# Two causal attention layers, each with a gated MLP, over 2048 tokens

A Trainium2 kernel in Tile, and a series of changes to it. Each change is traced through the code, then its result is given.

The kernel runs two attention layers, the first with rotary angles and four key-value heads, and a dequantised gated MLP after each, over four blocks of 512 tokens. Work is written as lists of Python steps: `weave` places side steps (row maxima of the next unit, preparation of the next block, output projection) among the main score-and-value steps of a unit `(b, g)`. Scores use three double-bank `ps_s` slots, value sums use the one `ps_av` slot, and the transposes and projections done beside them share the one `ps_m` slot. `manual_schedule` keeps the listed engines in the order of the code, while tile dependencies supply the waits between engines. A tile's slot is free for the next tile of its tag once the last reader of the earlier one is done.

## The inputs

The reference program's inputs, by name, type and shape:

~~~text
L0_attn_a_x: float32 [1, 2048, 256]
L0_attn_a_Wq: float32 [256, 256]
L0_attn_a_bq: float32 [256]
L0_attn_a_Wk: float32 [64, 256]
L0_attn_a_bk: float32 [64]
L0_attn_a_Wv: float32 [64, 256]
L0_attn_a_bv: float32 [64]
L0_attn_a_Wo: float32 [256, 256]
L0_attn_a_bo: float32 [256]
L0_attn_b_Wq: float32 [256, 256]
L0_attn_b_Wk: float32 [256, 256]
L0_attn_b_Wv: float32 [256, 256]
L0_attn_b_Wo: float32 [256, 256]
L0_ffn_gate_W_packed: int32 [2048, 128]
L0_ffn_gate_scales: float32 [2048, 8]
L0_ffn_up_W_packed: int32 [2048, 128]
L0_ffn_up_scales: float32 [2048, 8]
L0_ffn_down_W_packed: int32 [256, 1024]
L0_ffn_down_scales: float32 [256, 64]
~~~

## The kernel

This version passes the check below.

~~~python
from contextlib import ExitStack
import concourse.bass as bass
import concourse.tile as tile
from concourse import mybir
from concourse._compat import with_exitstack
from concourse.masks import make_identity
F32 = mybir.dt.float32
F32R = mybir.dt.float32r
BF16 = mybir.dt.bfloat16
U8 = mybir.dt.uint8
U32 = mybir.dt.uint32
I32 = mybir.dt.int32
FP8 = mybir.dt.float8e4
AF = mybir.ActivationFunctionType
ALU = mybir.AluOpType
AX = mybir.AxisListType
PSUM = bass.MemoryType.PSUM
P = 128
S = 2048
D = 256
NH = 16
HD = 16
NKV = 4
NG = NH // 4
MLP = 2048
NFC = MLP // P
TB = 512
NB = S // TB
NT = TB // P
EPS = 1e-5
NEG = -(2.0 ** 127)
QK_SCALE = HD ** -0.5
GELU_A = 0.044715
GELU_C = 0.7978845608028654
VW = HD + 1
V_PAD = 32 - VW
def weave(main, side, rest=0):
    done = 0
    for n, step in enumerate(main):
        first, *second = step if isinstance(step, tuple) else (step,)
        first()
        want = min(len(side), -(-(n + 1) * len(side) // max(1, len(main) - rest)))
        while done < want:
            side[done]()
            done += 1
        for f in second:
            f()
    while done < len(side):
        side[done]()
        done += 1
def blend(a, b):
    keyed = [((n + 0.5) / len(a), 0, n, f) for n, f in enumerate(a)]
    keyed += [((n + 0.5) / len(b), 1, n, f) for n, f in enumerate(b)]
    return [f for *_, f in sorted(keyed, key=lambda k: k[:3])]
def cut(steps, n):
    while 0 < n < len(steps) and getattr(steps[n - 1], "open", False):
        n += 1
    return steps[:n], steps[n:]
def holding(f):
    f.open = True
    return f
@with_exitstack
def tile_hybrid_layers(
    ctx: ExitStack,
    tc: tile.TileContext,
    x: bass.AP,
    wq_a: bass.AP,
    wk_a: bass.AP,
    wv_a: bass.AP,
    wo_a: bass.AP,
    bq: bass.AP,
    bk: bass.AP,
    bv: bass.AP,
    bo: bass.AP,
    wq_b: bass.AP,
    wk_b: bass.AP,
    wv_b: bass.AP,
    wo_b: bass.AP,
    gate_p: bass.AP,
    gate_s: bass.AP,
    up_p: bass.AP,
    up_s: bass.AP,
    down_p: bass.AP,
    down_s: bass.AP,
    rope_cos: bass.AP,
    rope_sin: bass.AP,
    out: bass.AP,
):
    nc = tc.nc
    engines = mybir.EngineType
    ctx.enter_context(
        tc.manual_schedule(
            engines={engines.PE, engines.DVE, engines.Activation, engines.Pool, engines.SP}
        )
    )
    const = ctx.enter_context(tc.tile_pool(name="const", bufs=1))
    small = ctx.enter_context(tc.tile_pool(name="small", bufs=2))
    pre = ctx.enter_context(tc.tile_pool(name="pre", bufs=1))
    psum = ctx.enter_context(tc.tile_pool(name="psum", bufs=1, space=PSUM))
    dram = ctx.enter_context(tc.tile_pool(name="dram", bufs=1, space=bass.MemoryType.DRAM))
    def ps_s():
        return psum.tile([P, 2, 512], F32, tag="s", name="ps_s", bufs=3)
    def ps_av():
        return psum.tile([P, 512], F32, tag="av", name="ps_av")
    def ps_m():
        return psum.tile([P, 512], F32, tag="m", name="ps_m")
    xt = [const.tile([P, NT, D], F32, tag=f"x{b}", name=f"x{b}") for b in range(NB)]
    def load_x(b, part=slice(0, NT)):
        own = x[b * TB : (b + 1) * TB, :].rearrange("(t p) d -> p t d", p=P)
        nc.sync.dma_start(out=xt[b][:, part], in_=own[:, part])
    def load_w(parts, tag, pool, by):
        width = sum(w.shape[1] for w in parts)
        t = pool.tile([P, 2, width], F32, tag=tag, name=tag)
        at = 0
        for w in parts:
            n = w.shape[1]
            by.dma_start(
                out=t[:, :, at : at + n], in_=w.rearrange("(c p) n -> p c n", p=P)
            )
            at += n
        return t
    first_w = ctx.enter_context(ExitStack())
    once = first_w.enter_context(tc.tile_pool(name="once", bufs=1))
    cos_t = once.tile([P, S // P, HD], F32, tag="cos", name="cos_t")
    sin_t = once.tile([P, S // P, HD], F32, tag="sin", name="sin_t")
    def load_angles(part):
        for t, src in ((cos_t, rope_cos), (sin_t, rope_sin)):
            nc.sync.dma_start(
                out=t[:, part, :], in_=src.rearrange("(t p) d -> p t d", p=P)[:, part]
            )
    for i in range(0, NT, 2):
        load_x(0, slice(i, i + 2))
    load_angles(slice(0, NT))
    bqkv = once.tile([P, D + 2 * 64], F32, tag="bqkv", name="bqkv")
    for src, at in ((bq, 0), (bk, D), (bv, D + 64)):
        n = src.shape[1]
        nc.sync.dma_start(out=bqkv[:, at : at + n], in_=src.broadcast_to([P, n]))
    wqkv_a = load_w([wq_a, wk_a, wv_a], "wqkv_a", once, nc.scalar)
    bo_t = once.tile([P, D], F32, tag="bo", name="bo_t")
    nc.scalar.dma_start(out=bo_t, in_=bo.broadcast_to([P, D]))
    def later_loads():
        for b in range(1, NB):
            load_x(b)
        load_angles(slice(NT, S // P))
        return (
            load_w([wo_a], "wo", pre, nc.sync),
            load_w([wq_b, wk_b, wv_b], "wqkv_b", const, nc.sync),
        )
    neg_half = const.tile([P, NT], F32, tag="neg_half", name="neg_half")
    nc.gpsimd.memset(neg_half, -0.5)
    ident = const.tile([P, P], F32, tag="ident", name="ident")
    make_identity(nc, ident)
    ident_b = const.tile([P, P], BF16, tag="ident_b", name="ident_b")
    nc.vector.tensor_copy(ident_b, ident)
    mask_w = const.tile([P, 2, 2, P], BF16, tag="mask_w", name="mask_w")
    mask_t = const.tile([P, 2, 2, P // 2], BF16, tag="mask_t", name="mask_t")
    sel = const.tile([P, 2, P], BF16, tag="sel", name="sel")
    m_pad = const.tile([P, NT, 2, 64], BF16, tag="m_pad", name="m_pad")
    nrot = D + 64
    w_swap = once.tile([P, 2, nrot], F32, tag="w_swap", name="w_swap")
    b_swap = once.tile([P, nrot], F32, tag="b_swap", name="b_swap")
    bias = once.tile([P, 3, 2], F32, tag="bias", name="bias")
    def swapped_columns():
        for dst, src in (
            (b_swap.unsqueeze(1), bqkv[:, :nrot].unsqueeze(1)), (w_swap, wqkv_a[:, :, :nrot])
        ):
            for to, of in ((0, 1), (1, 0)):
                nc.gpsimd.tensor_copy(
                    dst.rearrange("p c (f two) -> p c f two", two=2)[:, :, :, to],
                    src.rearrange("p c (f two) -> p c f two", two=2)[:, :, :, of],
                )
    def turned_biases():
        pt = ps_av()
        for c in range(3):
            n = min(P, nrot - c * P)
            for k, src in ((0, bqkv), (1, b_swap)):
                nc.tensor.matmul(
                    pt[:n, 2 * c + k : 2 * c + k + 1], lhsT=src[0:1, c * P : c * P + n],
                    rhs=ident[0:1, 0:1], start=True, stop=True,
                )
        nc.vector.tensor_copy(bias[:, :2], pt[:, :4].rearrange("p (c k) -> p c k", k=2))
        nc.vector.tensor_copy(bias[:64, 2], pt[:64, 4:6])
    def masks(pool):
        w_f = pool.tile([64, 2, 2, P], F32, tag="w_f", name="w_f")
        t_f = pool.tile([64, 2, 2, P // 2], F32, tag="t_f", name="t_f")
        nc.gpsimd.memset(w_f, 0.0)
        nc.gpsimd.memset(t_f, 0.0)
        def put(to, fill, compare, base, step, row=1):
            nc.gpsimd.affine_select(
                out=to, in_=to, pattern=[[step, to.shape[1]]], compare_op=compare, fill=fill,
                base=base, channel_multiplier=row,
            )
        def triangles():
            for kind, alone in ((0, 63), (1, 0)):
                for part in range(2):
                    put(t_f[:, kind, part, :], NEG, ALU.is_ge, 0, *((-1,) if kind == 0 else (1, -1)))
                part = 1 - kind
                put(t_f[:, kind, part, :], NEG, ALU.not_equal, -alone, 0)
                if kind == 0:
                    put(w_f[:, 0, 0, :64], 1.0, ALU.not_equal, 0, -1)
                    put(w_f[:, 0, 1, 64:127], 1.0, ALU.not_equal, 0, -1)
                    put(w_f[:, 0, 1, :64], 1.0, ALU.not_equal, -alone, 0)
                else:
                    put(w_f[:, 1, 1, 64:], 1.0, ALU.not_equal, 0, -1)
                    put(w_f[:, 1, 0, 1:64], 1.0, ALU.not_equal, -1, -1)
                    put(w_f[:, 1, 0, 64:], 1.0, ALU.not_equal, -alone, 0)
        def both_halves():
            for to, of in ((mask_w, w_f), (mask_t, t_f)):
                nc.vector.tensor_copy(to[:64], of)
                nc.sync.dma_start(out=to[64:], in_=to[:64])
        def picks():
            sel_f = pool.tile([P, 2, P], F32, tag="sel_f", name="sel_f")
            nc.gpsimd.memset(sel_f, 0.0)
            for p in range(2):
                for r in range(2):
                    for h in range(3):
                        nc.gpsimd.affine_select(
                            out=sel_f[:, p, :], in_=sel_f[:, p, :], pattern=[[0, P]],
                            compare_op=ALU.not_equal, fill=1.0, base=-(64 * r + 3 * p + h),
                            channel_multiplier=1,
                        )
            nc.gpsimd.tensor_copy(sel, sel_f)
            nc.gpsimd.memset(m_pad, 0.0)
        return triangles, both_halves, picks
    wg = const.tile([P, 2, MLP], F32, tag="wg", name="wg")
    wu = const.tile([P, 2, MLP], F32, tag="wu", name="wu")
    wd_kept = dram.tile([P, NFC, D], F32, tag="wd_kept", name="wd_kept")
    def layernorm_steps(xb, held):
        def one(i):
            if i == 0:
                held["sums"] = small.tile([P, NT, 6], F32, tag="stats", name="stats")
                held["mv"] = small.tile([P, NT, 2], F32, tag="mv", name="mv")
            nc.vector.bn_stats(held["sums"][:, i, :], xb[:, i, :])
            nc.vector.bn_aggr(held["mv"][:, i, :], held["sums"][:, i, :])
        def root():
            ve = small.tile([P, NT], F32, tag="ve", name="ve")
            nc.vector.tensor_scalar(ve, held["mv"][:, :, 1], EPS, None, ALU.add)
            rstd = small.tile([P, NT], F32, tag="rstd", name="rstd")
            nc.gpsimd.tensor_tensor(rstd, ve, neg_half, ALU.pow)
            held["stats"] = (held["mv"], rstd)
        return [lambda i=i: one(i) for i in range(NT)] + [root]
    def normed(xb, i, stats):
        mv, rstd = stats
        xn = small.tile([P, D], F32, tag="xn", name="xn", bufs=4)
        nc.vector.tensor_scalar(
            xn, xb[:, i, :], mv[:, i, 0:1], rstd[:, i : i + 1], ALU.subtract, ALU.mult
        )
        return xn
    def new_xnT():
        return pre.tile([P, 2, TB], F32, tag="xnT", name="xnT", bufs=2)
    def dequant_steps(pool):
        def unpack(src, scale, results, done):
            held = {}
            n = TB // 4
            mag, sgn = 0x1C1C1C1C, 0x80808080
            def load():
                q = pool.tile([P, TB], I32, tag="dq_q", name="dq_q")
                nc.sync.dma_start(out=q, in_=src) if len(src.shape) == 2 else nc.sync.dma_start(
                    out=q.rearrange("p (c h) -> p c h", h=D), in_=src
                )
                s = pool.tile([P, TB], F32, tag="dq_s", name="dq_s")
                for r in range(8):
                    rows = s[16 * r : 16 * (r + 1), :]
                    row = scale(r)
                    if len(row.shape) == 3:
                        rows = rows.rearrange("p (c h) -> p c h", h=D)
                    nc.gpsimd.dma_start(out=rows, in_=row.broadcast_to(list(rows.shape)))
                held["q"], held["s"] = q, s
            def lowest():
                b8 = pool.tile([P, TB], U8, tag="dq_b", name="dq_b")
                nc.gpsimd.tensor_copy(
                    b8, held["q"].bitcast(U8).rearrange("p (n k) -> p n k", k=4)[:, :, 0]
                )
                held["w"] = b8.bitcast(U32)
            def move(k):
                w = held["w"]
                t = pool.tile([P, n], U32, tag=f"dq_t{k}", name="dq_t")
                v = pool.tile([P, n], U32, tag=f"dq_v{k}", name="dq_v")
                shift = (ALU.logical_shift_left, ALU.logical_shift_right)[k]
                nc.vector.tensor_scalar(t, w, 2, mag, shift, ALU.bitwise_and)
                if k == 0:
                    nc.vector.tensor_scalar(v, w, 4, sgn, shift, ALU.bitwise_and)
                else:
                    nc.vector.tensor_scalar(v, w, sgn, None, ALU.bitwise_and)
                e = pool.tile([P, n], U32, tag=f"dq_e{k}", name="dq_e")
                nc.vector.tensor_tensor(e, t, v, ALU.bitwise_or)
                held[k] = e
            def scaled(k):
                to = results()[k]
                code, sc = held[k].bitcast(FP8), held["s"]
                if len(to.shape) == 3:
                    code = code.rearrange("p (c h) -> p c h", h=D)
                    sc = sc.rearrange("p (c h) -> p c h", h=D)
                nc.vector.scalar_tensor_tensor(to, code, 64.0, sc, ALU.mult, ALU.mult)
                if k == 1 and done:
                    done()
            return [
                load, lowest, lambda: move(0), lambda: move(1), lambda: scaled(0), lambda: scaled(1)
            ]
        steps = []
        for k in range(MLP // TB):
            cols = slice(k * TB, (k + 1) * TB)
            for src, sc, w in ((gate_p, gate_s, wg), (up_p, up_s, wu)):
                steps += unpack(
                    src[:, cols], lambda r, sc=sc, cols=cols: sc[r : r + 1, cols],
                    lambda w=w, cols=cols: (w[:, 0, cols], w[:, 1, cols]), None,
                )
        d_p = down_p.rearrange("(c p) h -> p c h", p=P)
        d_s = down_s.rearrange("(c r) h -> r c h", r=8)
        for k in range(4):
            cc = slice(2 * k, 2 * k + 2)
            held = {}
            def results(held=held):
                if not held:
                    held["t"] = pool.tile([P, 4, D], F32, tag="dq_d", name="dq_d")
                w = held["t"].rearrange("p (c b) h -> p b c h", b=2)
                return w[:, 0], w[:, 1]
            def done(held=held, k=k):
                nc.sync.dma_start(out=wd_kept[:, 4 * k : 4 * k + 4, :], in_=held["t"])
            steps += unpack(
                d_p[:, cc, :], lambda r, cc=cc: d_s[r : r + 1, cc, :], results, done
            )
        return steps
    class Attention:
        def __init__(self, first, wqkv):
            self.first, self.wqkv = first, wqkv
            self.kvh = NKV if first else NH
            self.npair = NKV if first else NH // 2
            self.krows = self.kvh * HD
            self.kT, self.vv, self.qT, self.mT, self.att = {}, {}, {}, {}, {}
            self.q_d, self.k_d = {}, {}
            self.owed = []
        def place(self, pool, b):
            kvh = self.kvh
            self.kT[b] = pool.tile([P, self.npair, TB], F32R, tag=f"kT{b}", name=f"kT{b}")
            v_b = pool.tile([P, NT, kvh * VW + V_PAD], F32, tag=f"v{b}", name=f"v{b}")
            nc.gpsimd.memset(v_b[:, :, kvh * VW :], 0.0)
            ones = v_b[:, :, : kvh * VW].rearrange("p t (h c) -> p t h c", c=VW)
            nc.gpsimd.memset(ones[:, :, :, HD : HD + 1], 1.0)
            self.vv[b] = v_b
        def prep_steps(self, b, alone=False, load=False):
            first, wqkv, krows = self.first, self.wqkv, self.krows
            xb = xt[b]
            held = {}
            def norm(i):
                held["xn", i] = normed(xb, i, held["stats"])
            def add_bias():
                for i in range(NT):
                    nc.gpsimd.tensor_tensor(xb[:, i, :], xb[:, i, :], bo_t, ALU.add)
            def turn_x(n):
                if n == 0:
                    held["xnT"] = new_xnT()
                    if alone:
                        held["turned"] = ps_s()
                if alone:
                    pt = held["turned"][:, n, :]
                else:
                    pt = ps_m()
                for c in range(2):
                    for i in range(2):
                        nc.tensor.transpose(
                            pt[:, (2 * c + i) * P : (2 * c + i + 1) * P],
                            held["xn", 2 * n + i][:, c * P : (c + 1) * P], ident,
                        )
                nc.scalar.copy(
                    held["xnT"][:, :, 2 * n * P : 2 * (n + 1) * P],
                    pt.rearrange("p (c t) -> p c t", c=2),
                )
            def copies(k):
                if k == 0:
                    held["turns"] = self.wk.tile([P, 2, TB], F32, tag="turns", name="turns", bufs=1)
                table = (cos_t, sin_t)[k][:, b * NT : (b + 1) * NT, :]
                rep = self.wk.tile([P, NT, P // HD, HD], F32, tag="rep", name="rep")
                nc.gpsimd.tensor_copy(
                    rep, table.unsqueeze(2).broadcast_to([P, NT, P // HD, HD])
                )
                held["rep", k] = rep
            def turn_angles(k):
                if k == 0 and alone:
                    held["angles"] = ps_s()
                pt = held["angles"][:, k, :] if alone else ps_m()
                for i in range(NT):
                    nc.tensor.transpose(
                        pt[:, i * P : (i + 1) * P],
                        held["rep", k][:, i].rearrange("p h d -> p (h d)"), ident,
                    )
                nc.scalar.copy(held["turns"][:, k, :], pt)
            def project(pt, w, c, n):
                for kc in range(2):
                    nc.tensor.matmul(
                        pt[:n], lhsT=w[:, kc, c * P : c * P + n], rhs=held["xnT"][:, kc, :],
                        start=(kc == 0), stop=(kc == 1),
                    )
            def room(c, swapped):
                return ps_s()[:, 0, :] if alone else ps_m()
            def rotated(c, n, swapped):
                pt = room(c, swapped)
                project(pt, w_swap if swapped else wqkv, c, n)
                r = self.wk.tile([P, TB], F32, tag=f"r{swapped}", name="r", bufs=1)
                nc.vector.scalar_tensor_tensor(
                    r[:n], pt[:n], bias[:n, c, swapped : swapped + 1],
                    held["turns"][:n, swapped, :], ALU.add, ALU.mult,
                )
                if swapped:
                    by = nc.vector if alone else nc.gpsimd
                    by.tensor_tensor(r[:n], r[:n], held["of"][:n], ALU.add)
                held["of"] = r
            def rotated_pair(c, n):
                pt = ps_s()
                project(pt[:, 0, :], wqkv, c, n)
                project(pt[:, 1, :], w_swap, c, n)
                for swapped in range(2):
                    r = self.wk.tile([P, TB], F32, tag=f"r{swapped}", name="r", bufs=1)
                    nc.vector.scalar_tensor_tensor(
                        r[:n], pt[:n, swapped, :], bias[:n, c, swapped : swapped + 1],
                        held["turns"][:n, swapped, :], ALU.add, ALU.mult,
                    )
                    held["r", swapped] = r
                r = self.wk.tile([P, TB], F32, tag="sum", name="sum", bufs=2)
                nc.vector.tensor_tensor(
                    r[:n], held["r", 0][:n], held["r", 1][:n], ALU.add
                )
                held["of"] = r
            def plain(c, n):
                held["of"] = room(c, 0)
                project(held["of"], wqkv, c, n)
            def high(c, n):
                h = pre.tile([P, TB], F32R, tag="high", name="high", bufs=2)
                nc.scalar.copy(h[:n], held["of"][:n])
                held["high"] = h
            def low(c, n):
                to = dram.tile([2, n, TB], F32, tag=f"h{first}{b}{c}", name="h")
                h = held["high"]
                lo = pre.tile([P, TB], F32R, tag="low", name="low", bufs=2)
                nc.sync.dma_start(out=to[0], in_=h[:n].bitcast(F32))
                nc.vector.tensor_tensor(
                    lo[:n], held["of"][:n], h[:n].bitcast(F32), ALU.subtract
                )
                nc.sync.dma_start(out=to[1], in_=lo[:n].bitcast(F32))
                (self.q_d if c < 2 else self.k_d)[b, c] = to
            def value(n):
                pt = ps_s()[:, 0, :] if alone else ps_m()
                for i in range(2):
                    to = pt[:, i * krows : (i + 1) * krows]
                    t = (2 * n + i) * P
                    for c in range(2):
                        nc.tensor.matmul(
                            to, lhsT=held["xnT"][:, c, t : t + P],
                            rhs=wqkv[:, c, D + krows : D + 2 * krows],
                            start=(c == 0), stop=(c == 1),
                        )
                to = self.vv[b][:, 2 * n : 2 * n + 2, : self.kvh * VW].rearrange(
                    "p t (h c) -> p t h c", c=VW
                )[:, :, :, :HD]
                of = pt[:, : 2 * krows].rearrange("p (t h d) -> p t h d", t=2, d=HD)
                if first:
                    bias_v = bqkv[:, D + krows :].rearrange("p (h d) -> p h d", d=HD)
                    for i in range(2):
                        nc.vector.tensor_tensor(to[:, i], of[:, i], bias_v, ALU.add)
                else:
                    nc.scalar.copy(to, of)
            steps = layernorm_steps(xb, held)
            steps += [lambda k=k: copies(k) for k in range(2)] if first else []
            steps += [lambda i=i: norm(i) for i in range(NT)]
            steps += [lambda k=k: turn_angles(k) for k in range(2)] if first else []
            steps += [lambda: turn_x(0), lambda: turn_x(1)]
            steps += [turned_biases] if first and alone else []
            for c in [*range(2, (D + krows + P - 1) // P), 0, 1]:
                n = min(P, D + krows - c * P)
                if c == 1 and alone:
                    steps += [lambda: value(0), lambda: value(1)]
                if first and alone:
                    steps.append(lambda c=c, n=n: rotated_pair(c, n))
                elif first:
                    steps += [lambda c=c, n=n, s=s: rotated(c, n, s) for s in range(2)]
                else:
                    steps.append(holding(lambda c=c, n=n: plain(c, n)))
                steps += [holding(lambda c=c, n=n: high(c, n)), lambda c=c, n=n: low(c, n)]
                if c >= 2:
                    steps.append(lambda c=c: self.load_k(b, c))
                elif c == 0 and load:
                    steps += [lambda g=g: self.load_q(b, g) for g in range(2)]
            steps += [] if alone else [lambda: value(0), lambda: value(1)]
            return steps + ([add_bias] if first else [])
        def load_k(self, b, c):
            p0 = 4 * (c - 2)
            for r in range(2):
                for half in range(2):
                    of = self.k_d[b, c][half]
                    if self.first:
                        src = of.rearrange("(h d) t -> d h t", d=HD)
                    else:
                        src = of.rearrange("(h r d) t -> r d h t", r=2, d=HD)[r]
                    for copy in range(2):
                        row = 64 * r + 32 * copy + 16 * half
                        nc.gpsimd.dma_start(
                            out=self.kT[b][row : row + HD, p0 : p0 + 4, :].bitcast(F32), in_=src
                        )
        def load_q(self, b, g):
            to = self.qpool.tile([P, 2, TB], F32R, tag="qT", name="qT", bufs=3)
            rows = slice(64 * (g % 2), 64 * (g % 2) + 64)
            for half in range(2):
                src = self.q_d[b, g // 2][half, rows].rearrange("(h r d) t -> r d h t", r=2, d=HD)
                for r in range(2):
                    for copy in range(2):
                        row = 64 * r + 32 * half + 16 * copy
                        nc.sync.dma_start(out=to[row : row + HD].bitcast(F32), in_=src[r])
            self.qT[b, g] = to
        def key_rows(self, c, g, p, r, at):
            return self.kT[c][64 * r : 64 * r + 64, g if self.first else 2 * g + p, at]
        @staticmethod
        def add_mask(pt, kind, at):
            for part in range(2):
                to = slice(at + 64 * part, at + 64 * part + 64)
                for r in range(2):
                    rows = slice(64 * r, 64 * r + 64)
                    nc.tensor.matmul(
                        pt[:, r, to], lhsT=mask_w[rows, kind, part, :],
                        rhs=mask_t[rows, kind, part, :], start=False, stop=(part == 1),
                    )
        def settle(self, kind=None):
            due = [f for k, f in self.owed if kind in (None, k)]
            if due:
                due, self.owed = self.owed, []
                for _, f in due:
                    f()
        def max_steps(self, b, g):
            held = {}
            def scores(i, c, p):
                if not held:
                    held["mx"] = self.wk.tile([P, NT, 4, NB], F32, tag="mx", name="mx")
                w = TB if c < b else (i + 1) * P
                self.settle("max")
                pt = ps_s()
                for r in range(2):
                    nc.tensor.matmul(
                        pt[:, r, :w],
                        lhsT=self.qT[b, g][64 * r : 64 * r + 64, p, i * P : (i + 1) * P],
                        rhs=self.key_rows(c, g, p, r, slice(0, w)),
                        start=True, stop=(c < b),
                    )
                def masked():
                    self.add_mask(pt, 0, w - P)
                    reduced()
                def reduced():
                    nc.vector.tensor_reduce(
                        held["mx"][:, i, 2 * p : 2 * p + 2, c], pt[:, :, :w], AX.X, ALU.max
                    )
                if c == b:
                    self.owed.append(("max", masked))
                else:
                    reduced()
            def gather():
                self.settle()
                nm = self.wk.tile([P, NT, 4], F32, tag="nm", name="nm")
                nc.vector.tensor_reduce(
                    nm, held["mx"][:, :, :, : b + 1], AX.X, ALU.max, negate=True
                )
                to = m_pad[:, :, :, :6].rearrange("q t r (p s) -> q t p r s", s=3)
                rest = nm.rearrange("q t (p r) -> q t p r", r=2)
                nc.vector.tensor_copy(to[:, :, :, :, 0], rest)
                less = self.wk.tile([P, NT, 2, 2], F32, tag="rest", name="rest")
                nc.vector.tensor_tensor(less, rest, to[:, :, :, :, 0], ALU.subtract)
                nc.vector.tensor_copy(to[:, :, :, :, 1], less)
                nc.vector.tensor_tensor(
                    to[:, :, :, :, 2], less, to[:, :, :, :, 1], ALU.subtract
                )
            def turn():
                pt = ps_m()
                for i in range(NT):
                    nc.tensor.matmul(
                        pt[:, i * P : (i + 1) * P],
                        lhsT=m_pad[:, i].rearrange("p r c -> p (r c)"), rhs=ident_b,
                        start=True, stop=True,
                    )
                self.mT[b, g] = self.wk.tile([P, TB], BF16, tag="mT", name="mT")
                nc.scalar.copy(self.mT[b, g], pt)
            tiles = [(i, b) for i in reversed(range(NT))]
            tiles += [(i, c) for c in range(b) for i in range(NT)]
            steps = [lambda i=i, c=c, p=p: scores(i, c, p) for i, c in tiles for p in range(2)]
            return steps + [gather], turn
        def value_steps(self, b, g):
            order = [*range(NT * b, NT * (b + 1)), *range(NT * b)]
            held = {"pending": []}
            def values(half):
                self.settle()
                kt, q0, es_ = held["pending"][0]
                few = TB - q0 <= TB // 2
                if half == 1:
                    held["pending"].pop(0)
                    if few:
                        return
                elif kt == order[0]:
                    held["av"] = ps_av()
                own = slice(q0, TB) if few else slice(*((q0, TB // 2), (TB // 2, TB))[half])
                for j in range(4):
                    h = g if self.first else 4 * g + j
                    nc.tensor.matmul(
                        held["av"][32 * j : 32 * j + 32, own],
                        lhsT=self.vv[kt // NT][:, kt % NT, h * VW : h * VW + 32],
                        rhs=es_[j // 2][:, j % 2, own],
                        start=(kt == order[0] and half == 0), stop=(kt == order[-1] and (few or half == 1)),
                    )
            def pair(kt, p):
                q0 = max(0, kt - NT * b) * P
                diagonal = kt >= NT * b
                keys = slice((kt % NT) * P, (kt % NT + 1) * P)
                self.settle()
                pt = ps_s()
                for r in range(2):
                    nc.tensor.matmul(
                        pt[:, r, q0:], lhsT=sel[64 * r : 64 * r + 64, p, :],
                        rhs=self.mT[b, g][64 * r : 64 * r + 64, q0:], start=True, stop=False,
                    )
                for r in range(2):
                    nc.tensor.matmul(
                        pt[:, r, q0:], lhsT=self.key_rows(kt // NT, g, p, r, keys),
                        rhs=self.qT[b, g][64 * r : 64 * r + 64, p, q0:],
                        start=False, stop=not diagonal,
                    )
                e = self.wk.tile([P, 2, TB], F32, tag="e", name="e", bufs=4)
                def masked():
                    self.add_mask(pt, 1, q0)
                    exponentials()
                def exponentials():
                    nc.scalar.activation(e[:, :, q0:], pt[:, :, q0:], AF.Exp, scale=QK_SCALE)
                if diagonal:
                    self.owed.append(("exp", masked))
                else:
                    exponentials()
                if p == 0:
                    held["es"] = [e]
                else:
                    held["pending"].append((kt, q0, held["es"] + [e]))
            def end():
                values(0)
                values(1)
                o = pre.tile([P, TB], F32, tag="o", name="o")
                nc.scalar.copy(o, held["av"])
                held["o"] = o
            def divide():
                o = held["o"]
                pt = ps_m()
                for i in range(NT):
                    nc.tensor.transpose(
                        pt[:, i * P : (i + 1) * P], o[:, i * P : (i + 1) * P], ident
                    )
                heads = pt.rearrange("p (t j c) -> p t j c", t=NT, c=32)
                rec = small.tile([P, NT, 4], F32, tag="rec", name="rec")
                nc.vector.reciprocal(rec, heads[:, :, :, HD])
                if g == 0:
                    self.att[b] = pre.tile([P, NT, NG, 4, HD], F32, tag="att", name="att")
                nc.vector.tensor_tensor(
                    self.att[b][:, :, g], heads[:, :, :, :HD],
                    rec.unsqueeze(3).broadcast_to([P, NT, 4, HD]), ALU.mult,
                )
            steps = []
            for kt in order:
                for p in range(2):
                    scored = lambda kt=kt, p=p: pair(kt, p)
                    steps.append(scored if kt == order[0] else (scored, lambda p=p: values(p)))
            return steps, end, divide
        def out_steps(self, b):
            held = {}
            def turn(n):
                pt = ps_m()
                for i in range(2):
                    flat = self.att[b][:, 2 * n + i].rearrange("p g j c -> p (g j c)")
                    for c in range(2):
                        nc.tensor.transpose(
                            pt[:, (2 * i + c) * P : (2 * i + c + 1) * P],
                            flat[:, c * P : (c + 1) * P], ident,
                        )
                aT = pre.tile([P, 2, 2, P], F32, tag="aT", name="aT")
                nc.scalar.copy(aT, pt.rearrange("p (i c t) -> p i c t", i=2, c=2))
                held[n] = aT
            def project(n):
                po = ps_m()
                for i in range(2):
                    for c in range(2):
                        nc.tensor.matmul(
                            po[:, i * D : (i + 1) * D], lhsT=held[n][:, i, c, :],
                            rhs=self.wo[:, c, :], start=(c == 0), stop=(c == 1),
                        )
                to = xt[b][:, 2 * n : 2 * n + 2, :]
                nc.vector.tensor_tensor(
                    to, po.rearrange("p (i d) -> p i d", i=2), to, ALU.add
                )
            return [lambda n=n, f=f: f(n) for n in range(2) for f in (turn, project)]
        def run(self, extra, beside):
            units = [(b, g) for b in range(NB) for g in range(NG)]
            per_unit = -(-len(extra) // (len(units) - NG))
            ending, ahead = [], []
            for n, (b, g) in enumerate(units):
                more = []
                if g == 0 and b > 0:
                    more += self.out_steps(b - 1)
                if g == 0 and b + 1 < NB:
                    ahead = self.prep_steps(b + 1)
                    few = -(-(len(ahead) - (7 if self.first else 5)) // 2)
                if n >= NG:
                    more, extra = more + extra[:per_unit], extra[per_unit:]
                if g < 3:
                    part, ahead = cut(ahead, few)
                    more += part
                if n + 2 < len(units):
                    self.load_q(*units[n + 2])
                maxima, turn = [], None
                if n + 1 < len(units):
                    maxima, turn = self.max_steps(*units[n + 1])
                else:
                    more += beside
                steps, end, divide = self.value_steps(b, g)
                for at, step in zip((0, 2), ending):
                    scored, *summed = steps[at] if isinstance(steps[at], tuple) else (steps[at],)
                    steps[at] = (scored, step, *summed)
                if turn:
                    scored, summed = steps[-1]
                    steps[-1] = (scored, turn, summed)
                first = len(maxima) * 3 // len(steps)
                weave(steps[:3], maxima[:first])
                weave(steps[3:], blend(maxima[first:], more) if maxima else more, rest=3)
                ending = [end, divide]
            end()
            return [divide] + [lambda: None] * 2 + self.out_steps(NB - 1)
    class Mlp:
        def __init__(self, last):
            self.last = last
            self.xnT = {}
        def prep_steps(self, b):
            held = {}
            def norm(i):
                held["xn", i] = normed(xt[b], i, held["stats"])
            def turn(i):
                if i == 0:
                    self.xnT[b] = new_xnT()
                xn = held["xn", i].rearrange("p (f two) -> p two f", two=2)
                pt = ps_m()
                for c in range(2):
                    nc.tensor.transpose(pt[:, c * P : (c + 1) * P], xn[:, c, :], ident)
                nc.scalar.copy(
                    self.xnT[b][:, :, i * P : (i + 1) * P],
                    pt[:, : 2 * P].rearrange("p (c t) -> p c t", c=2),
                )
            return (
                layernorm_steps(xt[b], held) + [lambda i=i: norm(i) for i in range(NT)]
                + [lambda i=i: turn(i) for i in range(NT)]
            )
        def run(self, sides, downs):
            with tc.tile_pool(name="ff", bufs=2, reuse_waits="tile") as ff:
                wd = ff.tile([P, NFC, D], F32, tag="wd", name="wd", bufs=1)
                nc.sync.dma_start(out=wd, in_=wd_kept)
                for b in range(NB):
                    inter = ff.tile([P, NFC, TB], F32, tag="inter", name="inter", bufs=1)
                    def features(fc, b=b, inter=inter):
                        pt = ps_s()
                        for k, w in ((0, wg), (1, wu)):
                            for c in range(2):
                                nc.tensor.matmul(
                                    pt[:, k, :], lhsT=w[:, c, fc * P : (fc + 1) * P],
                                    rhs=self.xnT[b][:, c, :], start=(c == 0), stop=(c == 1),
                                )
                        gate, up = pt[:, 0, :], pt[:, 1, :]
                        t = ff.tile([P, TB], F32, tag="t", name="t", bufs=3)
                        nc.scalar.activation(t, gate, AF.Square)
                        nc.gpsimd.tensor_scalar(t, t, GELU_A, 1.0, ALU.mult, ALU.add)
                        nc.vector.tensor_tensor(t, gate, t, ALU.mult)
                        nc.scalar.activation(t, t, AF.Tanh, scale=GELU_C)
                        nc.vector.scalar_tensor_tensor(t, t, 1.0, gate, ALU.add, ALU.mult)
                        nc.vector.scalar_tensor_tensor(
                            inter[:, fc, :], t, 0.5, up, ALU.mult, ALU.mult
                        )
                    side = list(sides.get(b, []))
                    if b + 1 < NB:
                        side += self.prep_steps(b + 1)
                    weave([lambda fc=fc: features(fc) for fc in range(NFC)], side)
                    def down(i, part, b=b, inter=inter, held={}):
                        if part == 0:
                            held["po"] = ps_m() if i % 2 else ps_av()
                        po = held["po"]
                        for fc in range(4 * part, 4 * part + 4):
                            nc.tensor.matmul(
                                po[:, :D], lhsT=inter[:, fc, i * P : (i + 1) * P],
                                rhs=wd[:, fc, :], start=(fc == 0), stop=(fc == NFC - 1),
                            )
                        if part < 3:
                            return
                        nc.vector.tensor_tensor(
                            xt[b][:, i, :], po[:, :D], xt[b][:, i, :], ALU.add
                        )
                        if self.last:
                            r = (b * NT + i) * P
                            nc.sync.dma_start(out=out[r : r + P, :], in_=xt[b][:, i, :])
                    weave(
                        [lambda i=i, k=k: down(i, k) for i in range(NT) for k in range(NFC // 4)],
                        downs.get(b, []), rest=2,
                    )
    mlps = [Mlp(False), Mlp(True)]
    at = Attention(True, wqkv_a)
    with tc.tile_pool(name="wk1", bufs=2) as wk, tc.tile_pool(name="kv1", bufs=1) as kv:
        at.wk = at.qpool = wk
        with tc.tile_pool(name="init", bufs=1) as pool:
            triangles, both_halves, picks = masks(pool)
            triangles()
            at.place(kv, 0)
            for n, step in enumerate(at.prep_steps(0, alone=True, load=True)):
                step()
                if n == NT:
                    both_halves()
                if n == NT + 2:
                    swapped_columns()
                    picks()
            at.wo, wqkv_b = later_loads()
            for b in range(1, NB):
                at.place(kv, b)
            steps, turn = at.max_steps(0, 0)
            for step in steps + [turn]:
                step()
        with tc.tile_pool(name="dq", bufs=1, reuse_waits="tile") as pool:
            left = at.run(dequant_steps(pool), mlps[0].prep_steps(0))
    first_w.close()
    at = Attention(False, wqkv_b)
    with tc.tile_pool(name="kv20", bufs=1, reuse_waits="tile") as kv0, tc.tile_pool(
        name="wk2", bufs=2, reuse_waits="tile"
    ) as wk:
        at.qpool, at.wk = kv0, wk
        def place():
            at.place(kv0, 0)
            at.wo = load_w([wo_b], "wo", pre, nc.sync)
        steps, turn = at.max_steps(0, 0)
        mlps[0].run(
            {0: left, 2: [place]}, {2: at.prep_steps(0, alone=True, load=True), 3: steps}
        )
        turn()
        with tc.tile_pool(name="kv2", bufs=1, reuse_waits="tile") as kv:
            for b in range(1, NB):
                at.place(kv, b)
            left = at.run([], mlps[1].prep_steps(0))
    mlps[1].run({0: left}, {})
def kernel(**inputs):
    import numpy as np
    import concourse.bacc as bacc
    from concourse.bass_utils import run_bass_kernel_spmd
    def weight(name):
        return np.ascontiguousarray(np.asarray(inputs[name]).T)
    def row(name):
        return np.ascontiguousarray(inputs[name]).reshape(1, -1)
    def features(name):
        a = np.asarray(inputs[name]).T
        a = a.reshape(a.shape[0], MLP // 256, P, 2).transpose(0, 1, 3, 2)
        return np.ascontiguousarray(a).reshape(-1, MLP)
    inv_freq = np.float32(1.0) / np.float32(10000.0) ** (
        np.arange(0, HD, 2, dtype=np.float32) / np.float32(HD)
    )
    freqs = np.arange(S, dtype=np.float32)[:, None] * inv_freq[None, :]
    cos = np.repeat(np.cos(freqs), 2, axis=1)
    sin = np.stack((-np.sin(freqs), np.sin(freqs)), axis=-1).reshape(S, HD)
    a, b, f = "L0_attn_a_", "L0_attn_b_", "L0_ffn_"
    arrays = {
        "x": np.ascontiguousarray(inputs[a + "x"]).reshape(S, D),
        "wq_a": weight(a + "Wq"), "wk_a": weight(a + "Wk"), "wv_a": weight(a + "Wv"),
        "wo_a": weight(a + "Wo"),
        "bq": row(a + "bq"), "bk": row(a + "bk"), "bv": row(a + "bv"), "bo": row(a + "bo"),
        "wq_b": weight(b + "Wq"), "wk_b": weight(b + "Wk"), "wv_b": weight(b + "Wv"),
        "wo_b": weight(b + "Wo"),
        "gate_p": features(f + "gate_W_packed"), "gate_s": features(f + "gate_scales"),
        "up_p": features(f + "up_W_packed"), "up_s": features(f + "up_scales"),
        "down_p": weight(f + "down_W_packed"), "down_s": weight(f + "down_scales"),
        "rope_cos": np.ascontiguousarray(cos, dtype=np.float32),
        "rope_sin": np.ascontiguousarray(sin, dtype=np.float32),
    }
    nc = bacc.Bacc("TRN2", target_bir_lowering=False, num_devices=1)
    args = [
        nc.dram_tensor(name, v.shape, mybir.dt.from_np(v.dtype), kind="ExternalInput").ap()
        for name, v in arrays.items()
    ]
    args.append(nc.dram_tensor("out", (S, D), F32, kind="ExternalOutput").ap())
    with tile.TileContext(nc) as tc:
        tile_hybrid_layers(tc, *args)
    r = run_bass_kernel_spmd(nc, [arrays], core_ids=[0])
    return r.results[0]["out"].reshape(1, S, D)
~~~

## The check

Each version is built for the chip and then run in the instruction-level simulator with its race detector on. The run must end, and the outputs must be finite and agree with the reference within bounds. A version can fail by a data race (a PSUM bank conflict among them), a semaphore race, a deadlock, NaN or inf, wrong values, a read of memory that it has not written, or a refusal by the build. The simulator fills memory that was never written with NaN and refuses most reads of bytes that still belong to an earlier tile. Tile gives a tile its slot at its first write; tiles of one tag take their slots in the order in which the code first writes them, while other ready work may be reordered; a deadlock over slots is found when the kernel is built.

## Change 1, to the kernel above

~~~diff
--- before.py
+++ after.py
@@ -52,13 +52,6 @@
     keyed = [((n + 0.5) / len(a), 0, n, f) for n, f in enumerate(a)]
     keyed += [((n + 0.5) / len(b), 1, n, f) for n, f in enumerate(b)]
     return [f for *_, f in sorted(keyed, key=lambda k: k[:3])]
-def cut(steps, n):
-    while 0 < n < len(steps) and getattr(steps[n - 1], "open", False):
-        n += 1
-    return steps[:n], steps[n:]
-def holding(f):
-    f.open = True
-    return f
 @with_exitstack
 def tile_hybrid_layers(
     ctx: ExitStack,
@@ -474,8 +467,8 @@
                 elif first:
                     steps += [lambda c=c, n=n, s=s: rotated(c, n, s) for s in range(2)]
                 else:
-                    steps.append(holding(lambda c=c, n=n: plain(c, n)))
-                steps += [holding(lambda c=c, n=n: high(c, n)), lambda c=c, n=n: low(c, n)]
+                    steps.append(lambda c=c, n=n: plain(c, n))
+                steps += [lambda c=c, n=n, f=f: f(c, n) for f in (high, low)]
                 if c >= 2:
                     steps.append(lambda c=c: self.load_k(b, c))
                 elif c == 0 and load:
@@ -575,12 +568,11 @@
                     )
                 self.mT[b, g] = self.wk.tile([P, TB], BF16, tag="mT", name="mT")
                 nc.scalar.copy(self.mT[b, g], pt)
-            tiles = [(i, b) for i in reversed(range(NT))]
-            tiles += [(i, c) for c in range(b) for i in range(NT)]
+            tiles = [(i, c) for c in range(b + 1) for i in range(NT)]
             steps = [lambda i=i, c=c, p=p: scores(i, c, p) for i, c in tiles for p in range(2)]
             return steps + [gather], turn
         def value_steps(self, b, g):
-            order = [*range(NT * b, NT * (b + 1)), *range(NT * b)]
+            nk = NT * (b + 1)
             held = {"pending": []}
             def values(half):
                 self.settle()
@@ -590,7 +582,7 @@
                     held["pending"].pop(0)
                     if few:
                         return
-                elif kt == order[0]:
+                elif kt == 0:
                     held["av"] = ps_av()
                 own = slice(q0, TB) if few else slice(*((q0, TB // 2), (TB // 2, TB))[half])
                 for j in range(4):
@@ -599,7 +591,7 @@
                         held["av"][32 * j : 32 * j + 32, own],
                         lhsT=self.vv[kt // NT][:, kt % NT, h * VW : h * VW + 32],
                         rhs=es_[j // 2][:, j % 2, own],
-                        start=(kt == order[0] and half == 0), stop=(kt == order[-1] and (few or half == 1)),
+                        start=(kt == 0 and half == 0), stop=(kt == nk - 1),
                     )
             def pair(kt, p):
                 q0 = max(0, kt - NT * b) * P
@@ -655,10 +647,10 @@
                     rec.unsqueeze(3).broadcast_to([P, NT, 4, HD]), ALU.mult,
                 )
             steps = []
-            for kt in order:
+            for kt in range(nk):
                 for p in range(2):
                     scored = lambda kt=kt, p=p: pair(kt, p)
-                    steps.append(scored if kt == order[0] else (scored, lambda p=p: values(p)))
+                    steps.append((scored, lambda p=p: values(p)) if kt else scored)
             return steps, end, divide
         def out_steps(self, b):
             held = {}
@@ -693,33 +685,32 @@
             ending, ahead = [], []
             for n, (b, g) in enumerate(units):
                 more = []
-                if g == 0 and b > 0:
-                    more += self.out_steps(b - 1)
                 if g == 0 and b + 1 < NB:
                     ahead = self.prep_steps(b + 1)
                     few = -(-(len(ahead) - (7 if self.first else 5)) // 2)
                 if n >= NG:
                     more, extra = more + extra[:per_unit], extra[per_unit:]
                 if g < 3:
-                    part, ahead = cut(ahead, few)
-                    more += part
+                    more, ahead = more + ahead[:few], ahead[few:]
                 if n + 2 < len(units):
                     self.load_q(*units[n + 2])
-                maxima, turn = [], None
+                steps, turn = [], None
                 if n + 1 < len(units):
-                    maxima, turn = self.max_steps(*units[n + 1])
+                    steps, turn = self.max_steps(*units[n + 1])
                 else:
                     more += beside
+                side = blend(steps, more) if steps else more
                 steps, end, divide = self.value_steps(b, g)
-                for at, step in zip((0, 2), ending):
-                    scored, *summed = steps[at] if isinstance(steps[at], tuple) else (steps[at],)
-                    steps[at] = (scored, step, *summed)
+                for at, step in enumerate(ending):
+                    steps[at] = (steps[at], step)
                 if turn:
                     scored, summed = steps[-1]
-                    steps[-1] = (scored, turn, summed)
-                first = len(maxima) * 3 // len(steps)
-                weave(steps[:3], maxima[:first])
-                weave(steps[3:], blend(maxima[first:], more) if maxima else more, rest=3)
+                    steps[-1] = (lambda turn=turn, scored=scored: (turn(), scored()), summed)
+                if g == 0 and b > 0:
+                    per_step = -(-(len(side) + 4) // (len(steps) - 3))
+                    for k, step in enumerate(self.out_steps(b - 1)):
+                        side.insert(2 * per_step + 2 * k, step)
+                weave(steps, side, rest=3)
                 ending = [end, divide]
             end()
             return [divide] + [lambda: None] * 2 + self.out_steps(NB - 1)
~~~

The change walks keys in ascending order, drops `cut` and `holding`, puts `end` and `divide` on the next unit's first two steps, runs `turn` before the last score, and inserts `out_steps` into `side`. Two things are to be checked: whether `out_steps` reads `self.att` only after `divide` has filled it, and whether no other `ps_m` tile is first written between `plain` and its `low`.

`end` sits on step 0 of the next unit and `divide` on step 1. With M side steps, insertions included, `weave` has run ceil(2M/(len(steps) - 3)) of them after step 1. That is at most `2 * per_step`, the index of the first inserted `out_steps` entry, so `self.att` is filled before it is read.

In the second layer `prep_steps` has 27 steps and `few` is 11. Unit (0, 2) therefore gets `plain`, `high`, `low` of chunk 1 and two `value` steps, blended with 9 maxima: 14 side steps against 8 main steps. With `rest=3`, three have run after step 0 and six after step 1. `plain` is at index 1, `high` at 4, `low` at 7. So `divide` writes its `ps_m` tile while the only slot of tag `m` holds `plain`'s tile.

That slot is freed by `low`'s subtract on `nc.vector`. Ahead of it in that queue, strict FIFO by the Trainium skill's page "PSUM — Partial Sum Buffer", stands `divide`'s `reciprocal`, which needs the transposes that wait for the slot. The circle closes.

Verdict: it deadlocks.

Result: the version deadlocked.

~~~text
DeadlockException: Deadlock detected!
Tile ps_m_9484 (needed by I-9485, InstMatmult from kernel.py::637) is waiting for a slot of tag 'm' of pool 'psum' (bufs=1); all of that tag's slots are held by ps_m_9433.
If the tiles on a line above must be live at the same time, raise bufs= for their tag or give some of them another tag.
  line 869, in kernel: with tile.TileContext(nc) as tc:
~~~

## Change 2, to the kernel above

~~~diff
--- before.py
+++ after.py
@@ -474,8 +474,8 @@
                 elif first:
                     steps += [lambda c=c, n=n, s=s: rotated(c, n, s) for s in range(2)]
                 else:
-                    steps.append(holding(lambda c=c, n=n: plain(c, n)))
-                steps += [holding(lambda c=c, n=n: high(c, n)), lambda c=c, n=n: low(c, n)]
+                    steps.append(lambda c=c, n=n: plain(c, n))
+                steps += [lambda c=c, n=n, f=f: f(c, n) for f in (high, low)]
                 if c >= 2:
                     steps.append(lambda c=c: self.load_k(b, c))
                 elif c == 0 and load:
@@ -575,12 +575,11 @@
                     )
                 self.mT[b, g] = self.wk.tile([P, TB], BF16, tag="mT", name="mT")
                 nc.scalar.copy(self.mT[b, g], pt)
-            tiles = [(i, b) for i in reversed(range(NT))]
-            tiles += [(i, c) for c in range(b) for i in range(NT)]
+            tiles = [(i, c) for c in range(b + 1) for i in range(NT)]
             steps = [lambda i=i, c=c, p=p: scores(i, c, p) for i, c in tiles for p in range(2)]
             return steps + [gather], turn
         def value_steps(self, b, g):
-            order = [*range(NT * b, NT * (b + 1)), *range(NT * b)]
+            nk = NT * (b + 1)
             held = {"pending": []}
             def values(half):
                 self.settle()
@@ -590,7 +589,7 @@
                     held["pending"].pop(0)
                     if few:
                         return
-                elif kt == order[0]:
+                elif kt == 0:
                     held["av"] = ps_av()
                 own = slice(q0, TB) if few else slice(*((q0, TB // 2), (TB // 2, TB))[half])
                 for j in range(4):
@@ -599,7 +598,7 @@
                         held["av"][32 * j : 32 * j + 32, own],
                         lhsT=self.vv[kt // NT][:, kt % NT, h * VW : h * VW + 32],
                         rhs=es_[j // 2][:, j % 2, own],
-                        start=(kt == order[0] and half == 0), stop=(kt == order[-1] and (few or half == 1)),
+                        start=(kt == 0 and half == 0), stop=(kt == nk - 1),
                     )
             def pair(kt, p):
                 q0 = max(0, kt - NT * b) * P
@@ -655,10 +654,10 @@
                     rec.unsqueeze(3).broadcast_to([P, NT, 4, HD]), ALU.mult,
                 )
             steps = []
-            for kt in order:
+            for kt in range(nk):
                 for p in range(2):
                     scored = lambda kt=kt, p=p: pair(kt, p)
-                    steps.append(scored if kt == order[0] else (scored, lambda p=p: values(p)))
+                    steps.append((scored, lambda p=p: values(p)) if kt else scored)
             return steps, end, divide
         def out_steps(self, b):
             held = {}
@@ -716,7 +715,7 @@
                     steps[at] = (scored, step, *summed)
                 if turn:
                     scored, summed = steps[-1]
-                    steps[-1] = (scored, turn, summed)
+                    steps[-1] = (turn, scored, summed)
                 first = len(maxima) * 3 // len(steps)
                 weave(steps[:3], maxima[:first])
                 weave(steps[3:], blend(maxima[first:], more) if maxima else more, rest=3)
~~~

The change walks keys in ascending order in `max_steps` and `value_steps`, removes the `holding` marks from `plain` and `high`, and runs `turn` before the last step's score. Two things are to be checked: whether `gather` has filled `m_pad` before `turn` reads it, and whether no other `ps_m` tile is first written between `plain` and its `low`.

`weave` calls a step's first entry before that step's share of the side list, so `turn` now runs at the head of the last step. In the second layer's unit (0, 1) there are 8 main steps and 9 maxima, the last being `gather`. `first` is 9 * 3 // 8 = 3, which leaves 6 maxima and 11 `more` steps for the five steps of `steps[3:]`. With `rest=3`, nine are done after the first of the five and all 17 after the second; `turn` heads the fifth. For any length, the list is drained three steps before the end. `gather` opens with `self.settle()`, which runs whatever reduction is still owed by the diagonal tile that now comes last, then writes `m_pad`. `turn` reads a filled `m_pad`.

Without marks `cut` is a plain slice. Of 27 steps, `few` of 11 gives group 0 everything up to `turn_x`, group 1 chunks 2, 3 and 0 whole, group 2 chunk 1 and the values. They meet only `steps[3:]`, after `divide` on step 2 and before `turn`. Maxima and `pair` draw `ps_s`, `values` draws `ps_av`, so tag `m` stays with `plain` until `low`.

Verdict: it passes the check.

Result: the version passed the check.

## Change 3, on top of change 2

~~~diff
--- before.py
+++ after.py
@@ -1,4 +1,5 @@
 from contextlib import ExitStack
+from itertools import zip_longest
 import concourse.bass as bass
 import concourse.tile as tile
 from concourse import mybir
@@ -154,6 +155,8 @@
     nc.vector.tensor_copy(ident_b, ident)
     mask_w = const.tile([P, 2, 2, P], BF16, tag="mask_w", name="mask_w")
     mask_t = const.tile([P, 2, 2, P // 2], BF16, tag="mask_t", name="mask_t")
+    nothing = const.tile([P, TB], BF16, tag="nothing", name="nothing")
+    nc.vector.memset(nothing, 0.0)
     sel = const.tile([P, 2, P], BF16, tag="sel", name="sel")
     m_pad = const.tile([P, NT, 2, 64], BF16, tag="m_pad", name="m_pad")
     nrot = D + 64
@@ -396,7 +399,7 @@
             def rotated(c, n, swapped):
                 pt = room(c, swapped)
                 project(pt, w_swap if swapped else wqkv, c, n)
-                r = self.wk.tile([P, TB], F32, tag=f"r{swapped}", name="r", bufs=1)
+                r = self.wk.tile([P, TB], F32, tag=f"r{swapped}", name="r", bufs=2 - swapped)
                 nc.vector.scalar_tensor_tensor(
                     r[:n], pt[:n], bias[:n, c, swapped : swapped + 1],
                     held["turns"][:n, swapped, :], ALU.add, ALU.mult,
@@ -465,6 +468,15 @@
             steps += [lambda k=k: turn_angles(k) for k in range(2)] if first else []
             steps += [lambda: turn_x(0), lambda: turn_x(1)]
             steps += [turned_biases] if first and alone else []
+            if first and not alone:
+                turned = lambda c, s: lambda: rotated(c, krows if c == 2 else P, s)
+                halves = lambda c: [
+                    lambda f=f: f(c, krows if c == 2 else P) for f in (high, low)
+                ]
+                steps += [turned(2, 0), turned(2, 1), turned(0, 0), *halves(2)]
+                steps += [lambda: self.load_k(b, 2), turned(0, 1), turned(1, 0), *halves(0)]
+                steps += [turned(1, 1), lambda: value(0), *halves(1), lambda: value(1)]
+                return steps + [add_bias]
             for c in [*range(2, (D + krows + P - 1) // P), 0, 1]:
                 n = min(P, D + krows - c * P)
                 if c == 1 and alone:
@@ -567,6 +579,10 @@
                 )
             def turn():
                 pt = ps_m()
+                for _ in range(4 if (b, g) <= (1, 0) else 0):
+                    nc.tensor.matmul(
+                        pt, lhsT=sel[:, 0, :], rhs=nothing, start=True, stop=True
+                    )
                 for i in range(NT):
                     nc.tensor.matmul(
                         pt[:, i * P : (i + 1) * P],
@@ -696,7 +712,7 @@
                     more += self.out_steps(b - 1)
                 if g == 0 and b + 1 < NB:
                     ahead = self.prep_steps(b + 1)
-                    few = -(-(len(ahead) - (7 if self.first else 5)) // 2)
+                    few = -(-(len(ahead) - (6 if self.first else 5)) // 2)
                 if n >= NG:
                     more, extra = more + extra[:per_unit], extra[per_unit:]
                 if g < 3:
@@ -721,7 +737,7 @@
                 weave(steps[3:], blend(maxima[first:], more) if maxima else more, rest=3)
                 ending = [end, divide]
             end()
-            return [divide] + [lambda: None] * 2 + self.out_steps(NB - 1)
+            return [divide] + self.out_steps(NB - 1)
     class Mlp:
         def __init__(self, last):
             self.last = last
@@ -769,9 +785,8 @@
                         nc.vector.scalar_tensor_tensor(
                             inter[:, fc, :], t, 0.5, up, ALU.mult, ALU.mult
                         )
-                    side = list(sides.get(b, []))
-                    if b + 1 < NB:
-                        side += self.prep_steps(b + 1)
+                    kinds = [sides.get(b, []), self.prep_steps(b + 1) if b + 1 < NB else []]
+                    side = [f for two in zip_longest(*kinds) for f in two if f]
                     weave([lambda fc=fc: features(fc) for fc in range(NFC)], side)
                     def down(i, part, b=b, inter=inter, held={}):
                         if part == 0:
~~~

The change reorders the first layer's later `prep_steps` so chunks overlap, gives `r0` two buffers in `rotated`, adds zero matmuls from `nothing` to `turn`, and interleaves the MLP side steps. Two things are to be checked: whether tag `r0` may have differing `bufs` in `rotated` and `rotated_pair`, and whether `held["of"]` is the named chunk's finished sum whenever `high` and `low` read it.

The tag is `f"r{swapped}"`. `rotated` now asks for `bufs=2 - swapped`, two slots for `r0` and one for `r1`; `rotated_pair` keeps `bufs=1`. Both use `self.wk`, the pool `wk1` that stays open through block 0's preparation and `at.run`. `rotated_pair` comes first: `prep_steps(0, alone=True, load=True)` calls it for three chunks, so `r0` has one slot. Block 1's list has 31 steps and `few` is 13, so unit (0, 1) begins with two `turn_x` steps and then `turned(2, 0)`, which asks the same pool for `r0` with two. One tag cannot have two slot counts in a pool.

`held["of"]` is a second fault. Every `rotated` ends in `held["of"] = r`, and `turned(0, 0)` stands between `turned(2, 1)` and `halves(2)`. `high` and `low` of the key chunk would read chunk 0's unfinished product; `halves(0)` would likewise read chunk 1's, left by `turned(1, 0)`. Those wrong values would need a run. The request for `r0` is refused while the kernel is built, so it is met first.

Verdict: the build refuses it.

Result: the version was refused by the build.

~~~text
AssertionError: In a pool, same tags must have the same bufs, align_bytes and offset, but bufs 2 != 1 or align_bytes 32 != 32 or offset None != None for r0
  line 737, in run: weave(steps[3:], blend(maxima[first:], more) if maxima else more, rest=3)
  line 45, in weave: side[done]()
  line 472, in <lambda>: turned = lambda c, s: lambda: rotated(c, krows if c == 2 else P, s)
  line 402, in rotated: r = self.wk.tile([P, TB], F32, tag=f"r{swapped}", name="r", bufs=2 - swapped)
~~~
